# Gated cross-attention followed by two rotary attention and gated MLP layers

A Trainium2 kernel in raw Bass, and a series of changes to it. Each change is traced through the code, then its result is given.

The kernel first runs cross-attention over 32 pairs of batch rows in a software-pipelined `body`, then a two-trip `Fori` over layers, each with `att_loop` over 32 tiles and `mlp_loop` over 8 groups of four tiles. Every engine has its own instruction stream in a block: the tensor engine fills eight PSUM banks, the scalar engine copies, exponentiates and applies Gelu, the vector engine reduces, normalises and adds residuals, and Pool computes powers and products in SBUF. Named semaphores in `A` and `M` count finished stages per tile or group, and each `need` adds the layer's base to the count it waits for. Many SBUF buffers have two slots chosen by the parity `p`, while banks such as `bank[0]` are reused from group to group. Phase semaphores `s_A`, `s_M` and `s_ready` separate attention, MLP and the weight loads.

## The inputs

The reference program's inputs, by name, type and shape:

~~~text
x: float32 [64, 64, 128]
ctx_1024: float32 [64, 64, 128]
mask_BxS2_bk0: bool [64, 64]
g_xattn: float32 [1]
g_ffn: float32 [1]
L0_xattn_Wq: float32 [128, 1024]
L0_xattn_Wkv: float32 [128, 2048]
L0_xattn_Wout: float32 [1024, 128]
L0_xattn_bout: float32 [128]
L0_xattn_g_media: float32 [128]
L0_xattn_b_media: float32 [128]
L0_xattn_g_latent: float32 [128]
L0_xattn_b_latent: float32 [128]
L0_ffn_wqkv: float32 [2, 128, 1536]
L0_ffn_q_scale: float32 [2, 64]
L0_ffn_k_scale: float32 [2, 64]
L0_ffn_wo: float32 [2, 512, 128]
L0_ffn_ln_g: float32 [2, 128]
L0_ffn_ln_b: float32 [2, 128]
L0_ffn_w1: float32 [2, 128, 682]
L0_ffn_b1: float32 [2, 682]
L0_ffn_w2: float32 [2, 341, 128]
L0_ffn_b2: float32 [2, 128]
~~~

## The kernel

This version passes the check below. Parts that the changes do not touch are left out, as marked.

~~~python
import concourse.bass as bass
from concourse import mybir
from contextlib import ExitStack
fp32 = mybir.dt.float32
bf16 = mybir.dt.bfloat16
fp32r = mybir.dt.float32r
u8 = mybir.dt.uint8
ALU = mybir.AluOpType
ACT = mybir.ActivationFunctionType
AX = mybir.AxisListType
BATCH, SEQ, DIM = 64, 64, 128
P = 128
PAIRS = BATCH // 2
XH, DH = 16, 64
HPB = XH // 2
KEYS = 2 * SEQ
FH = 8
INNER = FH * DH
LAYERS = 2
HID = DIM * 4 * 2 // 3
HB = [(0, 128), (128, 128), (256, HID - 256)]
GROUP = 4
GROUPS = PAIRS // GROUP
EPS = 1e-5
NEG = -1e30
X_SCALE = DH ** -0.5
F_SCALE = 8.0
def valid(i, n):
    return not isinstance(i, int) or 0 <= i < n
def wait(eng, sem, value):
    if not isinstance(value, int) or value > 0:
        eng.wait_ge(sem, value)
def att_loop(eng, tile, base, n, lead_in):
    def need(sem, value):
        if not isinstance(value, int) or value > 0:
            eng.wait_ge(sem, base + value)
    for t in range(6):
        lead_in(need, t - n)
        tile(need, t, t % 2)
    with eng.Fori(3, n // 2 - 1) as k:
        tile(need, k * 2, 0)
        tile(need, k * 2 + 1, 1)
    for t in range(n - 2, n + 4):
        lead_in(need, t - n)
        tile(need, t, t % 2)
def mlp_need(eng, base, base3):
    def need(sem, value, triple=False):
        if not isinstance(value, int) or value > 0:
            eng.wait_ge(sem, (base3 if triple else base) + value)
    return need
def mlp_loop(eng, group, need, n):
    group(need, 0, 0)
    group(need, 1, 1)
    with eng.Fori(1, n // 2 - 1) as k:
        group(need, k * 2, 0)
        group(need, k * 2 + 1, 1)
    for g in range(n - 2, n + 1):
        group(need, g, g % 2)
def build(nc, x, ctx_t, mask, g_x, g_f, wq, wkv, wout, bout, g_media, b_media, g_latent, b_latent,
# ... lines 60 to 63 left out
    with stack:
        stack.enter_context(nc.allow_non_contiguous_dma(reason="parameters that lie one to a partition"))
        def sb(name, shape, dt=fp32):
            return stack.enter_context(nc.sbuf_tensor(name, shape, dt))
        def sem(name):
            return stack.enter_context(nc.semaphore(name))
        NB = 2 * pairs
        XC = sb("XC", [P, BATCH, DIM])
        X1 = sb("X1", [P, pairs, DIM])
        Y = XC[:, 0:pairs, :]
        XS = XC[:, PAIRS:BATCH, :].rearrange("p (k a) d -> p k (a d)", k=4)
# ... lines 75 to 80 left out
        G = sb("G", [P, DIM])
# ... lines 82 to 88 left out
        ST = sb("ST", [P, 2, 2, 6])
        MX = sb("MX", [P, 2, 2, 2])
# ... lines 91 to 100 left out
        XN = sb("XN", [P, 2, 2, DIM])
        KN = sb("KN", [P, 2, 2, DIM])
        KXh = sb("KXh", [P, 2, 2, DIM], fp32r)
        KXl = sb("KXl", [P, 2, 2, DIM], fp32r)
        KT = sb("KT", [P, 2, 2, KEYS])
        QP = sb("QP", [P, 2, 2, XH, SEQ])
        YT = sb("YT", [P, 2, XH, 2, SEQ])
# ... lines 108 to 112 left out
        WT = YTf[:, 0:3 * XH * DH].rearrange("p (w c o) -> p w c o", w=3, o=DIM)
# ... lines 114 to 148 left out
        FT = YTf[:, 0:1024].rearrange("p (c n) -> p c n", n=P)
        V = sb("V", [P, 2, 2, 4, DH])
        Pf = sb("Pf", [P, 2, 4, 2, SEQ])
        fm = sb("fm", [P, 2, 4, 2])
        fs = sb("fs", [P, 2, 4, 2])
        fr = sb("fr", [P, 2, 4, 2])
# ... lines 155 to 157 left out
        MV = sb("MV", [P, GROUP, 2])
        ve = sb("ve", [P, GROUP])
        rs = sb("rs", [P, GROUP])
        hn = YTf[:, 2560:3072].rearrange("p (t d) -> p t d", d=DIM)
        nT = YTf[:, 3072:3584]
# ... lines 163 to 167 left out
        bank = [stack.enter_context(nc.psum_tensor(f"bank{i}", [P, 512], fp32)) for i in range(8)]
# ... lines 169 to 183 left out
        N_CONST = 8
        FIRST = min(12, NB)
# ... lines 186 to 188 left out
        s_mw = sem("mlp_weights_loaded")
        s_A = sem("attention_phase_done")
        s_M = sem("mlp_phase_done")
        s_ready = sem("layer_input_tiles")
        s_rt = sem("rotary_tables_built")
# ... lines 194 to 198 left out
        LW, MW = 5, 11
        RAW_FREE = 3 * PAIRS // 4
        @block.sync
        def _(sp):
            sp.dma_start(ident[:, :], ident_d).then_inc(s_id, 16)
            sp.dma_start(Wq[:, :], wq).then_inc(s_wq, 16)
            for i, r in enumerate((slice(0, FIRST), slice(FIRST, NB))):
                sp.dma_start(XC[0:SEQ, r, :], ctx_t[r].rearrange("b s d -> s b d")).then_inc(s_in[i], 16)
                sp.dma_start(XC[SEQ:P, r, :], x[r].rearrange("b s d -> s b d")).then_inc(s_in[i], 16)
                if i == 0:
                    sp.dma_start(Wkv[:, :], wkv).then_inc(s_wk, 16)
                    sp.dma_start(Wout[:, :, :], wout.rearrange("(c p) o -> p c o", p=P)).then_inc(s_wo_, 16)
            sp.dma_start(X1[:, :, :], x.rearrange("(t b) s d -> (b s) t d", b=2)).then_inc(s_xp, 16)
            def load_attention(lay):
                wl = wqkv[bass.ds(lay, 1)].rearrange("l p n -> (l p) n")
                sp.dma_start(Wraw, wl[:, 0:2 * INNER]).then_inc(s_lw, 16)
                sp.dma_start(Wqkv[:, :], wl[:, 2 * INNER:]).then_inc(s_lw, 16)
                sp.dma_start(Wo[:, :, :], wo[bass.ds(lay, 1)].rearrange("l (c p) o -> p (l c) o", p=P)).then_inc(s_lw, 16)
                sp.dma_start(qks[:, 0, :], q_scale[bass.ds(lay, 1), :].to_broadcast([P, DH])).then_inc(s_lw, 16)
                sp.dma_start(qks[:, 1, :], k_scale[bass.ds(lay, 1), :].to_broadcast([P, DH])).then_inc(s_lw, 16)
            def load_mlp(lay):
                sp.dma_start(W1raw, w1[bass.ds(lay, 1)].rearrange("l p n -> (l p) n")).then_inc(s_mw, 16)
                w2l = w2[bass.ds(lay, 1)].rearrange("l k o -> (l k) o")
                b1l = b1[bass.ds(lay, 1), :].rearrange("l k -> k l")
                for j, (h0, hn_) in enumerate(HB):
                    sp.dma_start(W2[0:hn_, j, :], w2l[h0:h0 + hn_, :]).then_inc(s_mw, 16)
                    sp.dma_start(b1a[0:hn_, j:j + 1], b1l[h0:h0 + hn_, :]).then_inc(s_mw, 16)
                    sp.dma_start(b1g[0:hn_, j:j + 1], b1l[HID + h0:HID + h0 + hn_, :]).then_inc(s_mw, 16)
                sp.dma_start(b2t[:, :], b2[bass.ds(lay, 1), :].to_broadcast([P, DIM])).then_inc(s_mw, 16)
            sp.wait_ge(s_XN, min(RAW_FREE, pairs))
            load_attention(0)
            sp.wait_ge(s_A, 1)
            load_mlp(0)
            with sp.Fori(1, LAYERS) as lay:
                sp.wait_ge(s_A, lay + 1)
                load_attention(lay)
                sp.wait_ge(s_M, lay + 1)
                sp.wait_ge(s_ready, lay * pairs + pairs)
                load_mlp(lay)
            stores = [(g, g + 2) for g in range(0, groups - 2, 2)] + [(groups - 2, groups - 1), (groups - 1, groups)]
            for g0, g1 in stores:
                if g1 < groups:
                    sp.wait_ge(s_fin, g1)
                else:
                    sp.wait_ge(s_fin_last, 1)
                r = slice(g0 * GROUP, g1 * GROUP)
                sp.dma_start(out.rearrange("(t b) s d -> (b s) t d", b=2)[:, r, :], Y[:, r, :]).then_inc(s_out, 16)
            sp.wait_ge(s_out, 16 * len(stores))
        s_S, s_max, s_sub, s_exp = sem("scores"), sem("maxima"), sem("shifted"), sem("exps")
        s_sum, s_rec, s_pn = sem("sums"), sem("reciprocals"), sem("probs_normalised")
        s_PT, s_PTe = sem("probs_transposed"), sem("probsT_in_sbuf")
        s_Y, s_Ye = sem("mixed_keys"), sem("mixed_keys_in_sbuf")
        s_xb, s_xg, s_xv, s_xr = sem("x_biased"), sem("x1_aggr"), sem("x1_var_eps"), sem("x1_rstd")
        s_Q, s_Qe = sem("queries"), sem("queries_in_sbuf")
        s_KG, s_KN = sem("keys_scaled"), sem("keys_ready")
        s_PTl = sem("probsT_split")
        s_st, s_ag, s_v1, s_r1 = sem("x_stats"), sem("x_aggr"), sem("x_var_eps"), sem("x_rstd")
        s_v2, s_r2, s_r3 = sem("x_var2"), sem("x_rstd2"), sem("x_rstd_product")
        s_KXh = sem("keys_high")
        s_KT, s_KTe, s_KX = sem("keys_transposed"), sem("keysT_in_sbuf"), sem("keys_copied")
        s_OUT, s_xa = sem("cross_out"), sem("cross_out_added")
        S_BANK, Q_BANK, PT_BANK, Y_BANK, OUT_BANK, KT_BANK = (0, 1), (2, 3), 4, 5, 6, 7
        label = {"yc": "copied", "h": "hT_psum", "he": "hT_sbuf", "hl": "hT_low_part", "qk": "qk_psum",
                 "qs": "qk_sbuf", "sqd": "squares", "ssd": "norms2", "cl": "norms2_clipped",
                 "rnd": "inv_norms", "qnd": "qk_normed", "rad": "cos_part", "rbd": "sin_part",
                 "ad": "qk_rotated", "v": "v_psum", "ve": "v_sbuf", "f": "qkT_psum", "fe": "qkT_sbuf",
                 "s": "f_scores", "m": "f_max", "sb": "f_shifted", "e": "f_exp", "su": "f_sum",
                 "r": "f_rec", "pn": "f_probs", "pt": "f_probsT_psum", "pte": "f_probsT_sbuf",
                 "o": "f_outT_psum", "ote": "f_outT_sbuf", "wo": "f_proj", "res": "f_residual"}
        A = {k: sem(v) for k, v in label.items()}
        mnames = {"hc": "m_unshifted", "h": "m_shifted", "bs": "m_stats", "ba": "m_aggr",
                  "ve": "m_var_eps", "rs": "m_rstd",
                  "hn": "m_normed", "t": "m_normedT", "te": "m_normedT_sbuf", "a": "m_up", "g": "m_gelu",
                  "u": "m_gated", "d": "m_down", "res": "m_residual",
                  "nh": "m_high_part", "nl": "m_low_part"}
        M = {k: sem(v) for k, v in mnames.items()}
        @block.tensor
        def _(pe):
            pe.wait_ge(s_id, 16)
            pe.wait_ge(s_wq, 16)
            for g in range(6):
                if g == 2:
                    pe.wait_ge(s_wk, 16)
                for i in range(4):
                    blk = 4 * (g % 2) + i
                    src = Wq if g < 2 else Wkv
                    c = (blk + (HPB if g >= 4 else 0)) * P
                    last = nc.tensor.transpose(bank[g][:, i * P:(i + 1) * P], src[:, c:c + P], ident[:, :])
                last.then_inc(s_tr, 1)
            for g in range(8):
                par, quad, isb = g // 2 % 2, g % 2, g // 4
                if g == 0:
# ... lines 291 to 325 left out
            def scores(t, par, uu):
# ... lines 327 to 334 left out
                m = mask_row[0:1, bass.ds(2 * t + b, 1), :].to_broadcast([1, 4, SEQ])
                sv = bank[S_BANK[uu % 2]][:, :].rearrange("p (a k) -> p a k", a=4)[:, :, 0:SEQ]
                nc.tensor.matmul(sv, ones_row[:, :], m,
                                 start=False, stop=True, skip_group_check=True).then_inc(s_S, 1)
            def mixed(t, par, uu):
# ... lines 340 to 346 left out
                last.then_inc(s_Y, 1)
            def cross_out(t, par, quarter):
                if quarter == 0:
                    pe.wait_ge(s_Ye, 4 * t + 4)
                    wait(pe, s_xa, t)
                for h in range(4 * quarter, 4 * quarter + 4):
                    last = nc.tensor.matmul(bank[OUT_BANK][:, 0:DIM], YT[:, par, h, :, :], Bm[:, h, :],
                                            start=(h == 0), stop=(h == XH - 1))
                if quarter == 3:
                    last.then_inc(s_OUT, 1)
            pe.wait_ge(s_aa, 2)
            pe.wait_ge(s_av, 2)
# ... lines 359 to 366 left out
            def body(t0):
                for dt in range(2):
                    t = t0 + dt
                    par = dt
                    for uu in range(4):
                        tl, ul = (t, 0) if uu == 3 else (t - 1, uu + 1)
                        if valid(t, pairs):
                            scores(t, par, uu)
                        if valid(t - 2, pairs):
                            cross_out(t - 2, par, uu)
                        if valid(tl, pairs):
                            probs_transposed(4 * tl + ul, ul)
                        if uu == 3 and valid(t + 2, pairs):
                            keys_transposed(t + 2, par)
                        if valid(t + 1, pairs):
                            queries(t + 1, 1 - par, uu)
                        if valid(t - 1, pairs):
                            mixed(t - 1, 1 - par, uu)
# ... lines 385 to 390 left out
            def att_tile(need, t, p):
                q = 1 - p
                if valid(t, pairs):
                    need(A["yc"], t + 1)
                    need(A["ve"], t - 1)
                    nc.tensor.matmul(bank[2][0:64, 0:P], yc[:, p, 0:64], ident[:, :], start=True, stop=True)
                    nc.tensor.matmul(bank[2][64:P, 0:P], yc[:, p, 64:P], shift[:, :],
# ... lines 398 to 414 left out
                if valid(t - 3, pairs):
# ... lines 416 to 418 left out
                    for c in range(4):
                        last = nc.tensor.transpose(bank[7][:, c * P:(c + 1) * P], Pf[:, q, c, :, :], ident[:, :])
                    last.then_inc(A["pt"], 1)
                if valid(t - 2, pairs):
# ... lines 423 to 438 left out
                if valid(t - 3, pairs):
                    j = t - 3
                    need(A["pte"], j + 1)
                    need(A["fe"], min(j + 2, pairs) if isinstance(j, int) else j + 2)
                    need(A["ve"], j + 1)
                    nc.tensor.matmul(bank[3][:, 0:8], identb[:, :], identb[:, 0:8], start=True, stop=True)
                    for c in range(4):
# ... lines 446 to 463 left out
                if valid(t - 3, pairs):
# ... lines 465 to 469 left out
                    last.then_inc(A["wo"], 1)
            def mlp_shifted(need, g):
                if valid(g, groups):
                    need(M["hc"], g + 1)
                    ytile = Y[:, bass.ds(g * GROUP, GROUP), :]
                    hb = bank[0][:, :].rearrange("p (t d) -> p t d", t=GROUP)
                    nc.tensor.matmul(hb[:, :, DIM // 2:], shift[:, :], ytile[:, :, DIM // 2:],
                                     start=True, stop=True).then_inc(M["h"], 1)
# ... lines 478 to 484 left out
            def mlp_group(need, g, p):
# ... lines 486 to 491 left out
                        for o, bk in ((0, 2 + k), (HID, 5 + k)):
                            for m, (l, r) in enumerate(((W1h, nTh), (W1h, nTl), (W1l, nTh))):
                                last = nc.tensor.matmul(bank[bk][0:hw, :], l[:, o + h0:o + h0 + hw], r[:, :],
                                                        start=(m == 0), stop=(m == 2))
                        last.then_inc(M["a"], 1)
                mlp_transposed(need, g + 1)
                mlp_shifted(need, g + 2)
                if valid(g - 1, groups):
                    j = g - 1
                    need(M["res"], j)
                    if isinstance(g, int) and g == groups:
                        need(M["u"], 3 * groups, True)
                    else:
                        need(M["u"], 3 * g + 2, True)
                    for k in range(GROUP):
                        for c, (h0, hw) in enumerate(HB):
                            last = nc.tensor.matmul(bank[3][:, k * DIM:(k + 1) * DIM],
                                                    u[0:hw, 1 - p, c, k * P:(k + 1) * P],
                                                    W2[0:hw, c, :], start=(c == 0), stop=(c == 2))
                    last.then_inc(M["d"], 1)
            with pe.Fori(0, LAYERS) as lay:
                li = lay * pairs
                gi = lay * groups
                gi3 = lay * (3 * groups)
                pe.wait_ge(s_lw, lay * (16 * LW) + 16 * LW)
                pe.wait_ge(s_ws, lay * 2 + 2)
                pe.wait_ge(s_M, lay + 1)
                need = mlp_need(pe, gi, gi3)
                def lead_in(att_need, late):
                    if late == 0:
                        mlp_shifted(need, 0)
                    if late == 2:
                        mlp_transposed(need, 0)
                        mlp_shifted(need, 1)
                att_loop(pe, att_tile, li, pairs, lead_in)
                pe.wait_ge(s_mw, lay * (16 * MW) + 16 * MW)
                pe.wait_ge(s_w1, lay * 2 + 2)
                pe.wait_ge(s_A, lay + 2)
                mlp_loop(pe, mlp_group, need, groups)
        @block.scalar
        def _(act):
            act.dma_start(mask_u8[:, :, :], mask[None, :, :]).then_inc(s_msk, 16)
            for dst, src in ((G[0:SEQ, :], g_media[None, :].to_broadcast([SEQ, DIM])),
                             (G[SEQ:P, :], g_latent[None, :].to_broadcast([SEQ, DIM])),
                             (Bt[0:SEQ, :], b_media[None, :].to_broadcast([SEQ, DIM])),
                             (Bt[SEQ:P, :], b_latent[None, :].to_broadcast([SEQ, DIM]))):
                act.dma_start(dst, src).then_inc(s_gb, 16)
            for dst, src in ((bout_t[:, :], bout[None, :].to_broadcast([P, DIM])),
                             (gates[:, 0:1], g_x[None, :].to_broadcast([P, 1])),
                             (gates[:, 1:2], g_f[None, :].to_broadcast([P, 1])),
                             (hT[:, 0, 0:SEQ], causal_d),
                             (shift[:, :], shift_d),
                             (rot[:, :, :], rot_d),
                             (yc[:, 0, 0:LAYERS], ln_g.rearrange("l p -> p l")),
                             (yc[:, 0, 2:2 + LAYERS], ln_b.rearrange("l p -> p l"))):
                act.dma_start(dst, src).then_inc(s_ctab, 16)
            for g in (0, 2, 4):
                act.wait_ge(s_tr, g + 1)
# ... lines 550 to 579 left out
            def exps(n, uu):
                act.wait_ge(s_sub, n + 1)
                act.activation(Pr[:, uu, :, :], Pr[:, uu, :, :], ACT.Exp, scale=X_SCALE).then_inc(s_exp, 1)
            def mixed_out(t, par, uu):
                b, half = uu // 2, uu % 2
                act.wait_ge(s_Y, 4 * t + uu + 1)
                wait(act, s_OUT, t - 1)
                src = bank[Y_BANK][:, :].rearrange("p (h q) -> p h q", q=SEQ)
                act.activation(YT[:, par, 8 * half:8 * half + 8, b, :], src, ACT.Copy).then_inc(s_Ye, 1)
# ... lines 589 to 592 left out
            def body(t0):
                for dt in range(2):
                    t = t0 + dt
                    par = dt
                    for uu in range(4):
                        tl, ul = (t, 0) if uu == 3 else (t - 1, uu + 1)
                        if uu == 0 and valid(t, pairs):
                            keys_high(t, par)
                        if valid(tl, pairs):
                            probsT_out(4 * tl + ul, ul)
                        if valid(t, pairs):
                            exps(4 * t + uu, uu)
                        if uu == 3 and valid(t + 2, pairs):
                            keysT_out(t + 2, par)
                        if valid(t + 1, pairs):
                            queries_out(t + 1, 1 - par, uu)
                        if valid(t - 1, pairs):
                            mixed_out(t - 1, 1 - par, uu)
# ... lines 611 to 618 left out
            def att_tile(need, t, p):
                q = 1 - p
                if valid(t, pairs):
                    need(A["h"], t + 1)
                    need(A["v"], t - 1)
                    act.activation(hTh[:, p, :], bank[2][:, 0:P], ACT.Copy)
                    act.activation(hT[:, p, :], bank[2][:, 0:P], ACT.Copy).then_inc(A["he"], 1)
                if valid(t - 2, pairs):
                    j = t - 2
                    need(A["f"], j + 1)
                    need(A["s"], j)
                    act.activation(FT[:, 0:4, :], bank[3][:, :], ACT.Copy)
                    act.activation(FT[:, 4:8, :], bank[4][:, :], ACT.Copy).then_inc(A["fe"], 1)
                if valid(t, pairs):
                    need(A["qk"], t + 1)
                    need(A["ssd"], t)
                    act.activation(sq[:, 0:8, :], bank[0][:, :], ACT.Square)
                    act.activation(sq[:, 8:16, :], bank[1][:, :], ACT.Square).then_inc(A["sqd"], 1)
                if valid(t - 3, pairs):
                    j = t - 3
                    need(A["pt"], j + 1)
                    need(A["o"], j)
                    act.activation(PTf[:, :, :], bank[7][:, :], ACT.Copy).then_inc(A["pte"], 1)
                if valid(t, pairs):
                    need(A["qnd"], t - 1)
                    act.activation(qs[:, p, 0, :, :], bank[0][:, :], ACT.Copy)
                    act.activation(qs[:, p, 1, :, :], bank[1][:, :], ACT.Copy).then_inc(A["qs"], 1)
                if valid(t, pairs) and valid(t + 1, pairs):
                    if isinstance(t, int) and t == 0:
                        need(s_ready, pairs)
                    copy_tile(t + 1, 1 - p)
                if valid(t - 3, pairs):
                    j = t - 3
                    need(A["o"], j + 1)
                    need(A["wo"], j)
                    act.activation(OTf[0:64, :, :], bank[3][0:64, :], ACT.Copy)
                    act.activation(OTf[64:P, :, :], bank[4][64:P, :], ACT.Copy).then_inc(A["ote"], 1)
                if valid(t - 2, pairs):
                    j = t - 2
                    need(A["sb"], j + 1)
                    act.activation(Pf[:, p, :, :, :], Pf[:, p, :, :, :], ACT.Exp, scale=F_SCALE).then_inc(A["e"], 1)
                if valid(t - 1, pairs):
                    j = t - 1
                    need(A["v"], j + 1)
                    need(A["o"], j - 1)
                    act.activation(V[:, q, :, :, :], bank[2][:, :], ACT.Copy).then_inc(A["ve"], 1)
            def copy_tile(t, p):
                act.activation(yc[:, p, :], Y[:, bass.ds(t, 1), :].rearrange("p o d -> p (o d)"),
                               ACT.Copy).then_inc(A["yc"], 1)
            def mlp_unshifted(need, g):
                if valid(g, groups):
                    need(M["hn"], g)
                    act.activation(bank[0][:, :].rearrange("p (t d) -> p t d", t=GROUP)[:, :, 0:DIM // 2],
                                   Y[:, bass.ds(g * GROUP, GROUP), 0:DIM // 2], ACT.Copy).then_inc(M["hc"], 1)
            def mlp_transposed_out(need, g):
                if valid(g, groups):
                    need(M["t"], g + 1)
                    need(M["nl"], g)
                    act.activation(nT[:, :], bank[1][:, :], ACT.Identity, bias=lnb[:, 0:1],
                                   scale=lng[:, 0:1]).then_inc(M["te"], 1)
            def mlp_group(need, g, p):
                if valid(g, groups):
                    for k, (h0, hw) in enumerate(HB):
                        need(M["a"], 3 * g + k + 1, True)
                        need(M["u"], 3 * g + k - 2, True)
                        act.activation(ge[0:hw, k, :], bank[5 + k][0:hw, :], ACT.Gelu,
                                       bias=b1g[0:hw, k:k + 1]).then_inc(M["g"], 1)
                        if k == 1:
                            mlp_unshifted(need, g + 2)
                mlp_transposed_out(need, g + 1)
            def mlp_weights_high(lay):
                act.wait_ge(s_mw, lay * (16 * MW) + 16 * MW)
                act.activation(W1h[:, :], W1raw, ACT.Copy).then_inc(s_w1, 1)
            def layer(lay):
                need = mlp_need(act, lay * groups, lay * (3 * groups))
                def lead_in(att_need, late):
                    if late == -1:
                        mlp_weights_high(lay)
                    if late == 0:
                        att_need(A["res"], GROUP)
                        att_need(A["qs"], pairs)
                        mlp_unshifted(need, 0)
                    if late == 2:
                        act.wait_ge(s_rt, lay * 2 + 2)
                        mlp_transposed_out(need, 0)
                        mlp_unshifted(need, 1)
                act.wait_ge(s_ready, lay * pairs + 1)
                copy_tile(0, 0)
                att_loop(act, att_tile, lay * pairs, pairs, lead_in)
                mlp_loop(act, mlp_group, need, groups)
            with act.Fori(0, LAYERS) as lay:
                layer(lay)
        @block.vector
        def _(dve):
# ... lines 713 to 741 left out
            def softmax_first(n, uu):
                dve.wait_ge(s_S, n + 1)
                sv = bank[S_BANK[uu % 2]][:, :].rearrange("p (h k) -> p h k", h=4)
                dve.tensor_reduce(mx[:, uu, :], sv, AX.X, ALU.max).then_inc(s_max, 1)
                dve.wait_ge(s_max, n + 1)
                wait(dve, s_PT, n - 3)
                dve.tensor_tensor(Pr[:, uu, :, :], sv, mx[:, uu, :, None].to_broadcast([P, 4, KEYS]),
                                  ALU.subtract).then_inc(s_sub, 1)
            def softmax_second(n, uu):
                dve.wait_ge(s_exp, n + 1)
                dve.tensor_reduce(sm[:, uu, :], Pr[:, uu, :, :], AX.X, ALU.add).then_inc(s_sum, 1)
                dve.wait_ge(s_sum, n + 1)
                dve.reciprocal(rc[:, uu, :], sm[:, uu, :]).then_inc(s_rec, 1)
            def add_cross(t):
                dve.wait_ge(s_OUT, t + 1)
                dve.wait_ge(s_xb, t + 1)
                x1 = X1[:, bass.ds(t, 1), :].rearrange("p o d -> p (o d)")
                dve.scalar_tensor_tensor(x1, bank[OUT_BANK][:, 0:DIM], tg[:, 0:1], x1,
                                         ALU.mult, ALU.add).then_inc(s_xa, 1)
            def x1_stats(t):
                dve.wait_ge(s_xa, t + 1)
                dve.memset(scratch[:, 5:6], 0.0)
                dve.bn_stats(ST1[:, :], X1[:, bass.ds(t, 1), :]).then_inc(s_bn, 1)
# ... lines 765 to 802 left out
            def body(t0):
                for dt in range(2):
                    t = t0 + dt
                    par = dt
                    for uu in range(4):
                        tl, ul = (t, 0) if uu == 3 else (t - 1, uu + 1)
                        t1, u1 = (t, uu - 1) if uu >= 1 else (t - 1, 3)
                        if valid(t, pairs):
                            softmax_first(4 * t + uu, uu)
                        if valid(t1, pairs):
                            softmax_second(4 * t1 + u1, u1)
                        if valid(tl, pairs):
                            probsT_split(4 * tl + ul, ul)
                        if uu == 3 and valid(t - 2, pairs):
                            add_cross(t - 2)
                            if isinstance(t, int) and t - 2 == pairs - 1:
                                dve.wait_ge(s_xa, pairs)
                                dve.memset(scratch[:, 2:3], 0.0).then_inc(s_M, 1)
                            x1_stats(t - 2)
                        if uu == 1 and valid(t - 3, pairs):
                            x1_normalise(t - 3)
                        if uu == 0 and valid(t + 2, pairs):
                            latents_rstd(t + 2, par)
                        if uu == 0 and valid(t + 3, pairs):
                            row_stats(t + 3, 1 - par)
                        if uu == 0 and valid(t + 2, pairs):
                            normalise(t + 2, par)
                        if uu == 2 and valid(t + 3, pairs):
                            second_variance(t + 3, 1 - par)
            body(0)
            dve.wait_ge(s_in[1], 32)
            dve.wait_ge(s_xp, 16)
            body(2)
            with dve.Fori(2, pairs // 2 - 2) as k:
                body(k * 2)
            body(pairs - 4)
            body(pairs - 2)
            body(pairs)
            body(pairs + 2)
            dve.wait_ge(s_xa, pairs)
            dve.memset(scratch[:, 1:2], 0.0).then_inc(s_A, 1)
            def att_tile(need, t, p):
                q = 1 - p
                if valid(t, pairs):
                    need(A["he"], t + 1)
                    need(A["qk"], t - 1)
                    dve.tensor_tensor(hTl[:, p, :], hT[:, p, :], hTh[:, p, :].bitcast(fp32),
                                      ALU.subtract).then_inc(A["hl"], 1)
                if valid(t - 4, pairs):
                    j = t - 4
                    need(A["wo"], j + 1)
                    y = Y[:, bass.ds(t - 4, 1), :].rearrange("p o d -> p (o d)")
                    dve.tensor_tensor(y, bank[7][:, 0:DIM], y, ALU.add).then_inc(A["res"], 1)
                if valid(t - 1, pairs):
                    j = t - 1
                    need(A["rnd"], j + 1)
                    need(A["qs"], j + 1)
                    need(A["rad"], j)
                    dve.tensor_tensor(qn[:, 0, :, :], qs[:, q, 0, :, :],
                                      rn[:, q, 0:8, None].to_broadcast([P, FH, DH]), ALU.mult)
                    dve.tensor_tensor(qn[:, 1, :, :], qs[:, q, 1, :, :],
                                      rn[:, q, 8:16, None].to_broadcast([P, FH, DH]),
                                      ALU.mult).then_inc(A["qnd"], 1)
                    need(A["qnd"], j + 1)
                    need(A["f"], j)
                    for o, s_ in ((0, 32), (32, 0)):
                        last = dve.tensor_tensor(rb[:, :, :, o:o + 32], qn[:, :, :, s_:s_ + 32],
                                                 RT2[:, :, None, o:o + 32].to_broadcast([P, 2, FH, 32]), ALU.mult)
                    last.then_inc(A["rbd"], 1)
                if valid(t, pairs):
                    need(A["sqd"], t + 1)
                    dve.tensor_reduce(ss[:, p, :], sq[:, :, :], AX.X, ALU.add).then_inc(A["ssd"], 1)
                    need(A["ssd"], t + 1)
                    dve.tensor_scalar(ss[:, p, :], ss[:, p, :], 1e-24, None, ALU.max).then_inc(A["cl"], 1)
                if valid(t - 2, pairs):
                    j = t - 2
                    need(A["s"], j + 1)
                    need(A["pt"], j - 1)
                    for e in range(2):
                        sv = bank[5 + e][:, 0:256].rearrange("p (c k) -> p c k", c=4)
                        last = dve.tensor_reduce(fm[:, p, :, e], sv, AX.X, ALU.max)
                    last.then_inc(A["m"], 1)
                    need(A["m"], j + 1)
                    for e in range(2):
                        sv = bank[5 + e][:, 0:256].rearrange("p (c k) -> p c k", c=4)
                        last = dve.tensor_tensor(Pf[:, p, :, e, :], sv,
                                                 fm[:, p, :, e:e + 1].to_broadcast([P, 4, SEQ]), ALU.subtract)
                    last.then_inc(A["sb"], 1)
                if valid(t - 1, pairs):
                    j = t - 1
                    need(A["rad"], j + 1)
                    need(A["rbd"], j + 1)
                    dve.tensor_tensor(rb[:, :, :, :], rb[:, :, :, :], ra[:, :, :, :], ALU.add).then_inc(A["ad"], 1)
                if valid(t - 2, pairs):
                    j = t - 2
                    need(A["e"], j + 1)
                    dve.tensor_reduce(fs[:, p, :, :], Pf[:, p, :, :, :], AX.X, ALU.add).then_inc(A["su"], 1)
                    need(A["su"], j + 1)
                    dve.reciprocal(fr[:, p, :, :], fs[:, p, :, :]).then_inc(A["r"], 1)
            def mlp_stats(need, g):
                if valid(g, groups):
                    need(M["h"], g + 1)
                    hb = bank[0][:, :].rearrange("p (t d) -> p t d", t=GROUP)
                    for k in range(GROUP):
                        last = dve.bn_stats(ST2[:, k, :], hb[:, k, :])
                    last.then_inc(M["bs"], 1)
                    need(M["bs"], g + 1)
                    dve.memset(scratch[:, 0:1], 0.0)
                    for k in range(GROUP):
                        last = dve.bn_aggr(MV[:, k, :], ST2[:, k, :])
                    last.then_inc(M["ba"], 1)
                    need(M["ba"], g + 1)
                    dve.tensor_scalar(ve[:, :], MV[:, :, 1], EPS, None, ALU.add).then_inc(M["ve"], 1)
            def mlp_normed(need, g):
                if valid(g, groups):
                    need(M["rs"], g + 1)
                    need(M["t"], g)
                    hb = bank[0][:, :].rearrange("p (t d) -> p t d", t=GROUP)
                    for k in range(GROUP):
                        last = dve.tensor_scalar(hn[:, k, :], hb[:, k, :], MV[:, k, 0:1], rs[:, k:k + 1],
                                                 ALU.subtract, ALU.mult)
                    last.then_inc(M["hn"], 1)
# ... lines 925 to 932 left out
            def mlp_group(need, g, p):
# ... lines 934 to 948 left out
                if valid(g - 1, groups):
                    need(M["res"], j + 1)
                    if isinstance(g, int) and g == groups:
                        dve.memset(scratch[:, 2:3], 0.0).then_inc(s_M, 1)
                    dve.tensor_tensor(y, y, b2t[:, None, :].to_broadcast([P, GROUP, DIM]), ALU.add).then_inc(s_ready, GROUP)
            with dve.Fori(0, LAYERS) as lay:
# ... lines 955 to 958 left out
                def lead_in(att_need, late):
                    if late == 1 - pairs:
                        dve.wait_ge(s_lw, lay * (16 * LW) + 16 * LW)
                        dve.tensor_tensor(RT1[:, :, :], rot[:, 0:2, :], qks[:, :, :], ALU.mult)
                        for o, s_ in ((0, 32), (32, 0)):
                            last = dve.tensor_tensor(RT2[:, :, o:o + 32], rot[:, 2:4, o:o + 32], qks[:, :, s_:s_ + 32], ALU.mult)
                        last.then_inc(s_rt, 1)
                        dve.wait_ge(s_rt, lay * 2 + 1)
                        dve.wait_ge(s_pm, 2)
                        dve.wait_ge(s_M, lay + 1)
                        dve.memset(scratch[:, 3:4], 0.0)
                        dve.tensor_copy(lng[:, :], lnp[:, bass.ds(lay, 1)])
                        dve.tensor_copy(lnb[:, :], lnp[:, bass.ds(lay + LAYERS, 1)]).then_inc(s_rt, 1)
                    if late == 0:
                        mlp_stats(need, 0)
                    if late == 1:
                        mlp_normed(need, 0)
                    if late == 3:
                        mlp_split(need, 0)
                        mlp_stats(need, 1)
                att_loop(dve, att_tile, li, pairs, lead_in)
                dve.wait_ge(A["res"], li + pairs)
                dve.memset(scratch[:, 1:2], 0.0).then_inc(s_A, 1)
                dve.wait_ge(s_mw, lay * (16 * MW) + 16 * MW)
                dve.memset(scratch[:, 3:4], 0.0)
# ... lines 984 to 989 left out
        def _(pool):
            pool.memset(minus_half[:, :], -0.5).then_inc(s_pm, 1)
            pool.wait_ge(s_pm, 1)
            def rows_rstd(t, par):
                pool.wait_ge(s_v1, t + 1)
                pool.tensor_tensor(R1[:, par, :], V1[:, par, :], minus_half[:, 0:2], ALU.pow).then_inc(s_r1, 1)
# ... lines 996 to 1036 left out
            def body(t0):
                for dt in range(2):
                    t = t0 + dt
                    par = dt
                    for uu in range(4):
                        n = 4 * t + uu
                        if uu == 0 and valid(t + 3, pairs):
                            rows_rstd(t + 3, 1 - par)
                        if uu == 1 and valid(t, pairs):
                            keys_low(t, par)
                        if uu == 1 and valid(t + 2, pairs):
                            scale_keys(t + 2, par)
                        if uu == 3 and valid(t + 3, pairs):
                            rows_rstd2(t + 3, 1 - par)
                        if uu == 2 and valid(t - 2, pairs):
                            add_bias(t - 2)
                        if valid(t, pairs):
                            pool.wait_ge(s_rec, n + 1)
                            pool.tensor_tensor(Pr[:, uu, :, :], Pr[:, uu, :, :],
                                               rc[:, uu, :, None].to_broadcast([P, 4, KEYS]), ALU.mult).then_inc(s_pn, 1)
                        if uu == 3 and valid(t - 2, pairs):
                            x1_rstd(t - 2)
# ... lines 1059 to 1067 left out
            def att_tile(need, t, p):
                q = 1 - p
                if valid(t - 3, pairs):
                    j = t - 3
                    need(A["r"], j + 1)
                    pool.tensor_tensor(Pf[:, q, :, :, :], Pf[:, q, :, :, :],
                                       fr[:, q, :, :, None].to_broadcast([P, 4, 2, SEQ]), ALU.mult).then_inc(A["pn"], 1)
                if valid(t - 1, pairs):
                    j = t - 1
                    need(A["qnd"], j + 1)
                    need(A["ad"], j)
                    pool.tensor_tensor(ra[:, :, :, :], qn[:, :, :, :],
                                       RT1[:, :, None, :].to_broadcast([P, 2, FH, DH]), ALU.mult).then_inc(A["rad"], 1)
                if valid(t, pairs):
                    need(A["cl"], t + 1)
                    pool.tensor_tensor(rn[:, p, :], ss[:, p, :], minus_half[:, 0:16], ALU.pow).then_inc(A["rnd"], 1)
            def mlp_rstd(need, g):
                if valid(g, groups):
                    need(M["ve"], g + 1)
                    pool.tensor_tensor(rs[:, :], ve[:, :], minus_half[:, 0:GROUP], ALU.pow).then_inc(M["rs"], 1)
            def mlp_group(need, g, p):
                mlp_rstd(need, g + 2)
# ... lines 1090 to 1101 left out
                def lead_in(att_need, late):
                    if late == 1 - pairs:
                        pool.wait_ge(s_rt, lay * 2 + 2)
                        pool.tensor_tensor(scratch[:, 4:5], minus_half[:, 0:1], minus_half[:, 0:1], ALU.add)
                    if late == 0:
                        mlp_weights_low(lay)
                    if late == 1:
                        mlp_rstd(need, 0)
# ... lines 1110 to 1119 left out
def tables():
# ... lines 1121 to 1137 left out
    rot = np.stack([cos * scale, cos / scale, sign * sin * scale, sign * sin / scale], 1).astype(np.float32)
    return ident, shift, causal, np.ascontiguousarray(np.concatenate([rot, rot], 0))
_INS = ["x", "ctx_1024", "mask_BxS2_bk0", "g_xattn", "g_ffn", "L0_xattn_Wq", "L0_xattn_Wkv",
        "L0_xattn_Wout", "L0_xattn_bout", "L0_xattn_g_media", "L0_xattn_b_media",
# ... lines 1142 to 1144 left out
def kernel(**inputs):
# ... lines 1146 to 1150 left out
    for name, a in [(n, inputs[n]) for n in _INS] + list(zip(("ident", "shift", "causal", "rot"), tables())):
        a = np.ascontiguousarray(a)
        arrays[f"in_{name}"] = a
        args.append(nc.dram_tensor(f"in_{name}", a.shape, mybir.dt.from_np(a.dtype), kind="ExternalInput").ap())
    shape = (BATCH, SEQ, DIM)
    args.append(nc.dram_tensor("out", shape, fp32, kind="ExternalOutput").ap())
    build(nc, *args)
    r = run_bass_kernel_spmd(nc, [arrays], core_ids=[0])
    return r.results[0]["out"]
~~~

## The check

Each version is built for the chip and then run in the instruction-level simulator with its race detector on. The run must end, and the outputs must be finite and agree with the reference within bounds. A version can fail by a data race (a PSUM bank conflict among them), a semaphore race, a deadlock, NaN or inf, wrong values, a read of memory that it has not written, or a refusal by the build. The simulator fills memory that was never written with NaN and refuses most reads of bytes that still belong to an earlier tile.

## Change 1, to the kernel above

This one passes the check and is taken as given; a later change starts from it.

~~~diff
--- before.py
+++ after.py
@@ -515,7 +515,7 @@
                 gi3 = lay * (3 * groups)
                 pe.wait_ge(s_lw, lay * (16 * LW) + 16 * LW)
                 pe.wait_ge(s_ws, lay * 2 + 2)
-                pe.wait_ge(s_M, lay + 1)
+                pe.wait_ge(s_M, lay * 1 + 1)
                 need = mlp_need(pe, gi, gi3)
                 def lead_in(att_need, late):
                     if late == 0:
@@ -526,7 +526,7 @@
                 att_loop(pe, att_tile, li, pairs, lead_in)
                 pe.wait_ge(s_mw, lay * (16 * MW) + 16 * MW)
                 pe.wait_ge(s_w1, lay * 2 + 2)
-                pe.wait_ge(s_A, lay + 2)
+                pe.wait_ge(s_A, lay * 1 + 2)
                 mlp_loop(pe, mlp_group, need, groups)
         @block.scalar
         def _(act):
~~~

## Change 2, to the kernel above

~~~diff
--- before.py
+++ after.py
@@ -841,6 +841,10 @@
             body(pairs + 2)
             dve.wait_ge(s_xa, pairs)
             dve.memset(scratch[:, 1:2], 0.0).then_inc(s_A, 1)
+            def score_rows(e):
+                return bank[5 + e][:, 0:256].rearrange("p (c k) -> p c k", c=4)
+            def row_maxima(p, e):
+                return dve.tensor_reduce(fm[:, p, :, e], score_rows(e), AX.X, ALU.max)
             def att_tile(need, t, p):
                 q = 1 - p
                 if valid(t, pairs):
@@ -872,20 +876,20 @@
                 if valid(t, pairs):
                     need(A["sqd"], t + 1)
                     dve.tensor_reduce(ss[:, p, :], sq[:, :, :], AX.X, ALU.add).then_inc(A["ssd"], 1)
+                if valid(t - 2, pairs):
+                    j = t - 2
+                    need(A["s"], j + 1)
+                    row_maxima(p, 0)
+                if valid(t, pairs):
                     need(A["ssd"], t + 1)
                     dve.tensor_scalar(ss[:, p, :], ss[:, p, :], 1e-24, None, ALU.max).then_inc(A["cl"], 1)
                 if valid(t - 2, pairs):
                     j = t - 2
-                    need(A["s"], j + 1)
+                    row_maxima(p, 1).then_inc(A["m"], 1)
+                    need(A["m"], j + 1)
                     need(A["pt"], j - 1)
                     for e in range(2):
-                        sv = bank[5 + e][:, 0:256].rearrange("p (c k) -> p c k", c=4)
-                        last = dve.tensor_reduce(fm[:, p, :, e], sv, AX.X, ALU.max)
-                    last.then_inc(A["m"], 1)
-                    need(A["m"], j + 1)
-                    for e in range(2):
-                        sv = bank[5 + e][:, 0:256].rearrange("p (c k) -> p c k", c=4)
-                        last = dve.tensor_tensor(Pf[:, p, :, e, :], sv,
+                        last = dve.tensor_tensor(Pf[:, p, :, e, :], score_rows(e),
                                                  fm[:, p, :, e:e + 1].to_broadcast([P, 4, SEQ]), ALU.subtract)
                     last.then_inc(A["sb"], 1)
                 if valid(t - 1, pairs):
~~~

The vector engine's `att_tile` takes the first half's row maxima before the `ss` clip and the second half's after it, and waits on `A["pt"]` only before the subtraction. Two things are to be checked: whether `A["s"]` can reach `j + 1` without tile `t`'s `A["cl"]`, and whether the increment of `A["m"]` on the second reduction covers both halves of `fm` before they are read.

Tile `t`'s `A["cl"]` is awaited by Pool's `need(A["cl"], t + 1)`, which feeds `rn`. The vector engine takes that up in step `t + 1`, through `need(A["rnd"], j + 1)`. Tile `j = t - 2` was normalised into `qn` in step `t - 1`, and its sum raised `A["ad"]` there. The scalar engine copies its `FT` ahead of the squares of tile `t`, and Pool's `A["pn"]` multiply for tile `t - 3` stands above the `A["cl"]` wait. The inputs of tile `j`'s scores lie upstream of tile `t`'s clip, so the earlier wait closes no circle.

Both `row_maxima` calls stand under `valid(t - 2, pairs)`, behind one `need(A["s"], j + 1)`, and `A["m"]` rises once per tile. The Trainium skill's PSUM page calls the VectorE queue strict FIFO, so the increment on the second reduction comes behind the first, and `need(A["m"], j + 1)` precedes both subtractions. Slot `p` of `fm` was last read for tile `j - 2`, whose `A["e"]` the vector engine has already awaited. `need(A["pt"], j - 1)` still precedes the write of `Pf`.

Verdict: it passes the check.

Result: the version passed the check.

## Change 3, to the kernel above

~~~diff
--- before.py
+++ after.py
@@ -841,6 +841,10 @@
             body(pairs + 2)
             dve.wait_ge(s_xa, pairs)
             dve.memset(scratch[:, 1:2], 0.0).then_inc(s_A, 1)
+            def score_rows(e):
+                return bank[5 + e][:, 0:256].rearrange("p (c k) -> p c k", c=4)
+            def row_maxima(p, e):
+                return dve.tensor_reduce(fm[:, p, :, e], score_rows(e), AX.X, ALU.max)
             def att_tile(need, t, p):
                 q = 1 - p
                 if valid(t, pairs):
@@ -872,6 +876,11 @@
                 if valid(t, pairs):
                     need(A["sqd"], t + 1)
                     dve.tensor_reduce(ss[:, p, :], sq[:, :, :], AX.X, ALU.add).then_inc(A["ssd"], 1)
+                if valid(t - 2, pairs):
+                    j = t - 2
+                    need(A["s"], j + 1)
+                    row_maxima(p, 0)
+                if valid(t, pairs):
                     need(A["ssd"], t + 1)
                     dve.tensor_scalar(ss[:, p, :], ss[:, p, :], 1e-24, None, ALU.max).then_inc(A["cl"], 1)
                 if valid(t - 2, pairs):
~~~

The vector engine's `att_tile` gains a wait on `A["s"]` and a `row_maxima(p, 0)` before the `ss` clip, while the later loop over both halves stays. Two things are to be checked: whether both writes of `fm[:, p, :, 0]` are ordered with each other and with the subtraction that reads it, and whether `A["s"]` can reach `j + 1` without tile `t`'s `A["cl"]`.

Step `t = 2` is the first with `valid(t - 2, pairs)`; there `p = 0` and `j = 0`. `row_maxima(p, 0)` writes `fm[:, 0, :, 0]` and carries no `then_inc`. The later loop writes the same slice with `e = 0`. Between them stand `need(A["ssd"], t + 1)`, the clip, `need(A["s"], j + 1)` and `need(A["pt"], j - 1)`. `A["ssd"]` at 3 is raised by the `ss` reduction, issued before the first write. `A["s"]` at 1 was already awaited before it. `A["pt"]` at -1 emits no wait. None of these waits covers the first write, so the second is unordered against it. The subtraction itself is covered, since `A["m"]` is raised by the last reduction.

The other place holds: tile `t`'s clip feeds `rn`, which the vector engine uses in step `t + 1`, while tile `j`'s `qn` dates from step `t - 1`.

The two unsynchronised writes of `fm` are a data race by the simulator's rule. The values in `fm` would be the same in either order, because both reductions take the same maxima of the same scores in bank 5.

Verdict: it fails with a data race.

Result: the version failed with a data race.

~~~text
RaceCondition: Single-core race (core 0)
WRITE(fm) without proper synchronization with prior op WRITE(fm) which is DVE instruction #1283, but this WRITE is only synchronized with DVE instructions through #1282.
Prior Instruction I-4660 : DVE TensorReduce wait:S[f_scores]>=R[DVE_tmp_4587] out=[dt.float32@fm_set:[[16, 128], [2, 4]]] in=[dt.float32@bank5_set:[[512, 128], [64, 4], [1, 64]]] op=AluOpType.max axis=AxisListType.X 
Current Instruction I-4664 : DVE TensorReduce wait:S[f_scores]>=R[DVE_tmp_4587] out=[dt.float32@fm_set:[[16, 128], [2, 4]]] in=[dt.float32@bank5_set:[[512, 128], [64, 4], [1, 64]]] op=AluOpType.max axis=AxisListType.X 
~~~

## Change 4, on top of change 1

~~~diff
--- before.py
+++ after.py
@@ -683,9 +683,8 @@
                         need(M["u"], 3 * g + k - 2, True)
                         act.activation(ge[0:hw, k, :], bank[5 + k][0:hw, :], ACT.Gelu,
                                        bias=b1g[0:hw, k:k + 1]).then_inc(M["g"], 1)
-                        if k == 1:
-                            mlp_unshifted(need, g + 2)
                 mlp_transposed_out(need, g + 1)
+                mlp_unshifted(need, g + 2)
             def mlp_weights_high(lay):
                 act.wait_ge(s_mw, lay * (16 * MW) + 16 * MW)
                 act.activation(W1h[:, :], W1raw, ACT.Copy).then_inc(s_w1, 1)
~~~

The scalar engine's `mlp_group` calls `mlp_unshifted(need, g + 2)` after `mlp_transposed_out(need, g + 1)`, no longer after the second Gelu. Two things are to be checked: whether the `M["t"]` and `M["nl"]` counts that `mlp_transposed_out` awaits can be reached before group `g + 2`'s `M["hc"]`, and whether outside the `valid(g, groups)` block `M["hc"]` still rises once per group.

The tensor engine's `mlp_group` raises `M["a"]` for three blocks, then calls `mlp_transposed(need, g + 1)`, and only after it `mlp_shifted(need, g + 2)`, which waits for `M["hc"]` at `g + 3`. The transposes behind `M["t"]` at `g + 2` thus stand ahead of that wait. They take `hn` of group `g + 1`, and `mlp_unshifted` for group `g + 2` itself waits for `M["hn"]` at `g + 2`, so that `hn` must precede this copy anyway. `M["nl"]` at `g + 1` counts group `g`'s low part, and the three Gelus above have awaited `M["a"]` up to `3 * g + 3`, from matmuls that read `nTl`. Neither count needs the copy.

`mlp_unshifted` has its own guard `valid(g, groups)`, here on `g + 2`. With 8 groups, `mlp_loop` passes 0, 1, then 2 to 5 from `Fori`, then 6, 7, 8, so the copy runs for groups 2 to 7 once each; the last three calls fail the guard. `lead_in` supplies groups 0 and 1. `M["hc"]` rises 8 times per layer, matching the base `lay * groups`, and the `M["hn"]` wait still keeps the write behind the reads of `bank[0]` in `mlp_normed`.

Verdict: it passes the check.

Result: the version passed the check.
